# Attention phase: a table of fixed places for the ring units on the tensor engine, in place of a queue with conditions

A Trainium2 kernel in raw Bass, reviewed for correctness before it was run.

## The reference

~~~python
import numpy as np
import jax
import jax.numpy as jnp
def _softmax(x, axis=-1):
    return jax.nn.softmax(x, axis=axis)
def _gelu(x):
    return jax.nn.gelu(x, approximate=True)
def _silu(x):
    return jax.nn.silu(x)
def _sigmoid(x):
    return jax.nn.sigmoid(x)
def _layernorm(x, axis=-1, eps=1e-05):
    m = jnp.mean(x, axis=axis, keepdims=True)
    v = jnp.var(x, axis=axis, keepdims=True)
    return (x - m) / jnp.sqrt(v + eps)
def _scatter_add(tgt, idx, src, axis=0):
    return tgt.at[idx].add(src)
def _segment_sum(src, seg, n):
    return jax.ops.segment_sum(src, seg, n)
kernel_name = 'mk_prb_d1_jaxref_r8_88ab10'
def setup_inputs(seed: int=0):
    np.random.seed(seed)
    _w = jnp.asarray
    def _L0_attn_setup():
        import jax, jax.numpy as jnp
        import numpy as np
        N_HEAD = 16
        D_MODEL = 256
        key = jax.random.key(seed)
        ks = jax.random.split(key, 9)
        B, T, C = (2, 256, D_MODEL)
        s = 1.0 / np.sqrt(C)
        return {'idx': jax.random.normal(ks[0], (B, T, C), dtype=jnp.float32), 'Wq': jax.random.normal(ks[1], (C, C), dtype=jnp.float32) * s, 'bq': jnp.zeros((C,), dtype=jnp.float32), 'Wk': jax.random.normal(ks[2], (C, C), dtype=jnp.float32) * s, 'bk': jnp.zeros((C,), dtype=jnp.float32), 'Wv': jax.random.normal(ks[3], (C, C), dtype=jnp.float32) * s, 'bv': jnp.zeros((C,), dtype=jnp.float32), 'Wo': jax.random.normal(ks[4], (C, C), dtype=jnp.float32) * s, 'bo': jnp.zeros((C,), dtype=jnp.float32)}
    _L0_attn_in = _L0_attn_setup()
    def _L0_ffn_setup():
        import jax, jax.numpy as jnp
        import numpy as np
        NUM_EXPERTS = 8
        TOP_K = 2
        HIDDEN = 256
        INTER = 256
        SWIGLU_LIMIT = 7.0
        BATCH, SEQ = (4, 256)
        key = jax.random.key(seed)
        k0, k1, k2, k3, k4 = jax.random.split(key, 5)
        x = jax.random.normal(k0, (BATCH, SEQ, HIDDEN), jnp.float32)
        Wr = jax.random.normal(k1, (HIDDEN, NUM_EXPERTS), jnp.float32) * 0.02
        Wg = jax.random.normal(k2, (NUM_EXPERTS, HIDDEN, INTER), jnp.float32) * 0.02
        Wu = jax.random.normal(k3, (NUM_EXPERTS, HIDDEN, INTER), jnp.float32) * 0.02
        Wd = jax.random.normal(k4, (NUM_EXPERTS, INTER, HIDDEN), jnp.float32) * 0.02
        return {'hidden_states': x, 'Wr': Wr, 'Wg': Wg, 'Wu': Wu, 'Wd': Wd}
    _L0_ffn_in = _L0_ffn_setup()
    _d = {'L0_attn_idx': _L0_attn_in['idx'], 'L0_attn_Wq': _L0_attn_in['Wq'], 'L0_attn_bq': _L0_attn_in['bq'], 'L0_attn_Wk': _L0_attn_in['Wk'], 'L0_attn_bk': _L0_attn_in['bk'], 'L0_attn_Wv': _L0_attn_in['Wv'], 'L0_attn_bv': _L0_attn_in['bv'], 'L0_attn_Wo': _L0_attn_in['Wo'], 'L0_attn_bo': _L0_attn_in['bo'], 'L0_ffn_Wr': _L0_ffn_in['Wr'], 'L0_ffn_Wg': _L0_ffn_in['Wg'], 'L0_ffn_Wu': _L0_ffn_in['Wu'], 'L0_ffn_Wd': _L0_ffn_in['Wd']}
    _x0 = _d['L0_attn_idx']
    _d['L0_attn_idx'] = jax.random.normal(jax.random.fold_in(jax.random.key(seed), 1), (4, 1024, 256), dtype=_x0.dtype)
    del _x0
    return _d
def reference(L0_attn_idx, L0_attn_Wq, L0_attn_bq, L0_attn_Wk, L0_attn_bk, L0_attn_Wv, L0_attn_bv, L0_attn_Wo, L0_attn_bo, L0_ffn_Wr, L0_ffn_Wg, L0_ffn_Wu, L0_ffn_Wd):
    def _L0_attn_ref(idx, Wq, bq, Wk, bk, Wv, bv, Wo, bo):
        import jax, jax.numpy as jnp
        import numpy as np
        N_HEAD = 16
        D_MODEL = 256
        B, T, C = idx.shape
        hs = C // N_HEAD
        def split_heads(x):
            return x.reshape(B, T, N_HEAD, hs).transpose(0, 2, 1, 3)
        q = split_heads(idx @ Wq + bq)
        k = split_heads(idx @ Wk + bk)
        v = split_heads(idx @ Wv + bv)
        scale = 1.0 / jnp.sqrt(jnp.asarray(hs, dtype=idx.dtype))
        scores = jnp.einsum('bhqd,bhkd->bhqk', q, k) * scale
        causal = jnp.tril(jnp.ones((T, T), dtype=bool))
        scores = jnp.where(causal, scores, -jnp.inf)
        attn = jax.nn.softmax(scores, axis=-1)
        out = jnp.einsum('bhqk,bhkd->bhqd', attn, v)
        out = out.transpose(0, 2, 1, 3).reshape(B, T, C)
        return out @ Wo + bo
    def _L0_ffn_ref(hidden_states, Wr, Wg, Wu, Wd):
        import jax, jax.numpy as jnp
        import numpy as np
        NUM_EXPERTS = 8
        TOP_K = 2
        HIDDEN = 256
        INTER = 256
        SWIGLU_LIMIT = 7.0
        BATCH, SEQ = (4, 256)
        router_logits = jnp.einsum('bsh,he->bse', hidden_states, Wr)
        topk_logits, selected = jax.lax.top_k(router_logits, TOP_K)
        router_probs = jax.nn.softmax(topk_logits, axis=-1)
        out = jnp.zeros_like(hidden_states)
        for e in range(NUM_EXPERTS):
            w_e = jnp.where(selected == e, router_probs, 0.0).sum(axis=-1, keepdims=True)
            g = jnp.einsum('bsh,hi->bsi', hidden_states, Wg[e])
            g = jnp.clip(jax.nn.silu(g), -SWIGLU_LIMIT, SWIGLU_LIMIT)
            u = jnp.einsum('bsh,hi->bsi', hidden_states, Wu[e])
            h = jnp.einsum('bsi,ih->bsh', g * u, Wd[e])
            out = out + h * w_e
        return out
    x = L0_attn_idx
    xn = _layernorm(x, axis=-1)
    x = x + _L0_attn_ref(xn, L0_attn_Wq, L0_attn_bq, L0_attn_Wk, L0_attn_bk, L0_attn_Wv, L0_attn_bv, L0_attn_Wo, L0_attn_bo) + _L0_ffn_ref(xn, L0_ffn_Wr, L0_ffn_Wg, L0_ffn_Wu, L0_ffn_Wd)
    return x
_drawn_inputs = setup_inputs
def setup_inputs(seed=0):
    import zlib
    import numpy as np
    out = dict(_drawn_inputs(seed))
    spreads = {'L0_attn_bq': (0.0, 0.72),
     'L0_attn_bk': (0.0, 0.8),
     'L0_attn_bv': (0.0, 0.1),
     'L0_attn_bo': (0.0, 0.1)}
    factors = {'L0_ffn_Wr': 5.54, 'L0_ffn_Wg': 4.828, 'L0_ffn_Wu': 4.769, 'L0_ffn_Wd': 4.777}
    for name, (base, spread) in spreads.items():
        noise = np.random.default_rng([zlib.crc32(name.encode()), seed]).standard_normal(out[name].shape)
        drawn = base * np.exp(spread * noise) if base else spread * noise
        out[name] = jnp.asarray(drawn.astype(out[name].dtype))
    for name, factor in factors.items():
        out[name] = (out[name] * factor).astype(out[name].dtype)
    return out
~~~

## The kernel before

This version passed the check below.

Parts that the change does not touch are left out, as marked.

~~~python
from contextlib import ExitStack
import numpy as np
import concourse.bass as bass
from concourse import mybir
F32 = mybir.dt.float32
F32R = mybir.dt.float32r
BF16 = mybir.dt.bfloat16
U32 = mybir.dt.uint32
ACT = mybir.ActivationFunctionType
ALU = mybir.AluOpType
AX = mybir.AxisListType
P = 128
B, T, C = 4, 1024, 256
H, D = 16, 16
E, I = 8, 256
EPS = 1e-5
LIMIT = 7.0
MASKED = -1e30
KC = C // P
TILES = B * T // P
SUP = 4
SW = SUP * P
NSUP = TILES // SUP
HG = 4
NG = H // HG
GROUPS = B * NG
GC = HG * D
QT = T // P
SCALE = 1.0 / D ** 0.5
VW = 32
Q_PARTS = [0, 0, 0, 1, 1, 2]
K_PARTS = [0, 1, 2, 0, 1, 0]
PR = D * len(Q_PARTS)
SR = PR + 3
STACKS = NG
MOE_UNROLL = 4
MOE_TILES = -(-((2 * B * T + E * (P - 1)) // P) // MOE_UNROLL) * MOE_UNROLL
ZERO_TILES = 8
def wait(engine, semaphore, value):
    if isinstance(value, int) and value <= 0:
        return
    engine.wait_ge(semaphore, value)
def wait_alone(engine, semaphore, value, passed):
    if isinstance(value, int) and value <= 0:
        return
    engine.wait_ge(semaphore, value)
    engine.sem_inc(passed, 1)
def semaphores(nc, stack, names):
    return [stack.enter_context(nc.semaphore(n)) for n in names.split()]
def setup_phase(nc, m, a):
    with ExitStack() as stack:
        w_raw = stack.enter_context(nc.sbuf_tensor("w_raw", [P, KC, 4 * C + E], F32))
        loaded, built, hi_ready, lo_ready = semaphores(
            nc, stack, "weights_loaded constants_built weights_hi weights_lo")
        block = stack.enter_context(nc.Block())
        rows = lambda w: w.rearrange("(k p) c -> p k c", p=P)
        @block.sync
        def _(sp):
            for w, at in ((a["Wq"], 0), (a["Wk"], C), (a["Wv"], 2 * C), (a["Wr"], 3 * C), (a["Wo"], 3 * C + E)):
                sp.dma_start(w_raw[:, :, at:at + w.shape[1]], rows(w)).then_inc(loaded, 16)
            for n, v in enumerate((a["bq"], a["bk"])):
                sp.dma_start(m["qk_bias"][:, n, :], v.rearrange("(k p) -> p k", p=P),
                             allow_slow_non_contiguous=True).then_inc(loaded, 16)
            for n, v in enumerate((a["bv"], a["bo"])):
                sp.dma_start(m["row_bias"][:, n, :], v.rearrange("(o c) -> o c", o=1).broadcast_to([P, C])).then_inc(loaded, 16)
        @block.scalar
# ... lines 67 to 91 left out
def project_phase(nc, m, x, xn_dram, parts_dram, slots_dram):
    with ExitStack() as stack:
        sb = lambda name, shape, dt=F32: stack.enter_context(nc.sbuf_tensor(name, shape, dt))
        ps = lambda name, shape: stack.enter_context(nc.psum_tensor(name, shape, F32))
# ... lines 96 to 115 left out
        PARTS_STORED = 16 * 3 * len(units)
# ... lines 117 to 144 left out
        def _(act):
# ... lines 146 to 149 left out
            def body(it, last):
                for par in range(2):
                    n = 2 * it + par
                    if not last:
                        root(n + 2, par)
                    if not (last and par):
                        hi(n + 1, 1 - par)
                    for u, (q, k) in enumerate(units):
                        act.wait_ge(qk_in_psum, 4 * n + u + 1)
                        wait(act, stored[par], PARTS_STORED * it)
# ... lines 160 to 166 left out
        def _(dve):
# ... lines 168 to 191 left out
            def body(it, last):
                for par in range(2):
                    n = 2 * it + par
                    if not last:
                        moments(n + 2, par, it + 1)
                    if not (last and par):
                        lo(n + 1, 1 - par)
                    if not last:
                        normalise(n + 2, par, it + 1)
                    for u, (q, k) in enumerate(units):
                        dve.wait_ge(part0_ready, 4 * n + u + 1)
                        wait(dve, part2_ready, 4 * (n - 1))
# ... lines 204 to 221 left out
        def _(pool):
# ... lines 223 to 227 left out
            def body(it, last):
                for par in range(2):
                    n = 2 * it + par
                    wait(pool, stored[par], PARTS_STORED * it)
                    for u, (q, k) in enumerate(units):
                        wait_alone(pool, rest_ready, 4 * n + u + 1, m["passed"])
                        nc.gpsimd.tensor_copy(part[:, par, 1, q, k], rest[:, par, q, k]).then_inc(part1_ready, 1)
# ... lines 235 to 240 left out
        def _(pe):
# ... lines 242 to 251 left out
            def body(it, last):
                for par in range(2):
                    n = 2 * it + par
                    if not (last and par):
                        transposes(n + 1, 1 - par)
                    pe.wait_ge(lo_ready, n + 1)
                    for u, (q, k) in enumerate(units):
                        wait(pe, rest_ready, 4 * n + u - 3)
                        terms = [(w, v, c) for c in range(KC) for w, v in passes(par)]
                        for i, (w, v, c) in enumerate(terms):
                            last_mm = nc.tensor.matmul(ps_qk[:, q, k], w[:, c, q * C + k * P:q * C + (k + 1) * P],
                                                       v[:, par, c], start=(i == 0), stop=(i == len(terms) - 1))
                        last_mm.then_inc(qk_in_psum, 1)
                    for j in range(SUP):
                        wait(pe, v_ready, SUP * n + j - 1)
                        for i, (w, v, c) in enumerate(terms):
                            last_mm = nc.tensor.matmul(ps_v[:, j % 2, :C + E], v[:, par, c, j * P:(j + 1) * P],
                                                       w[:, c, 2 * C:3 * C + E], start=(i == 0), stop=(i == len(terms) - 1))
                        last_mm.then_inc(v_in_psum, 1)
            transposes(0, 0)
            rounds(pe, body)
def route_phase(nc, m):
    with ExitStack() as stack:
        sb = lambda name, shape, dt=F32: stack.enter_context(nc.sbuf_tensor(name, shape, dt))
        ps = lambda name, shape: stack.enter_context(nc.psum_tensor(name, shape, F32))
# ... lines 277 to 310 left out
        def _(dve):
# ... lines 312 to 318 left out
            def best(scores, top, mark):
                link(nc.vector.tensor_reduce(top[:], scores, AX.X, ALU.max))
                link(tt(t0[:], scores, per_tile(top[:]), ALU.is_equal))
                link(tt(t0[:], t0[:], order[:], ALU.mult))
                link(nc.vector.tensor_reduce(pick[:], t0[:], AX.X, ALU.max))
                link(tt(mark[:], t0[:], per_tile(pick[:]), ALU.is_equal))
            dve.wait_ge(built, 4)
# ... lines 326 to 329 left out
            tt(chosen[:], first[:], second[:], ALU.add).then_inc(chosen_ready, 1)
            tt(gap[:], top2[:], top1[:], ALU.subtract).then_inc(gap_ready, 1)
            dve.wait_ge(exp_ready, 1)
            link(ts(total[:], gap[:], 1.0, None, ALU.add))
            link(nc.vector.reciprocal(m["weight"][:, 0], total[:]))
            link(tt(m["weight"][:, 1], gap[:], m["weight"][:, 0], ALU.mult))
            dve.wait_ge(counted, 1)
            link(nc.vector.tensor_copy(scan[:, 0], ps_count[:]))
            at, shift = 0, 1
            while shift < TILES:
                nc.vector.tensor_copy(scan[:, 1 - at, :shift], scan[:, at, :shift])
                link(tt(scan[:, 1 - at, shift:], scan[:, at, shift:], scan[:, at, :TILES - shift], ALU.add))
                at, shift = 1 - at, 2 * shift
            incl = scan[:, at]
            link(ts(need[:], incl[:, TILES - 1], 1.0 / P, (P - 1.0) / P - 0.498, ALU.mult, ALU.add))
            link(nc.vector.tensor_copy(need_int[:], need[:]))
            link(nc.vector.tensor_copy(need[:], need_int[:]))
            link(nc.vector.memset(start[:, 0], 0.0))
            link(nc.vector.tensor_copy(start[:, 0, 1:], need[:, :E - 1]))
            for n, shift in enumerate((1, 2, 4)):
                nc.vector.tensor_copy(start[:, n + 1, :shift], start[:, n, :shift])
                link(tt(start[:, n + 1, shift:], start[:, n, shift:], start[:, n, :E - shift], ALU.add))
            link(tt(t0[:], incl, ps_count[:], ALU.subtract))
            link(tt(t0[:], t0[:], ps_rank[:], ALU.add))
            link(ts(need[:], start[:, 3], float(P), None, ALU.mult))
            link(tt(t0[:], t0[:], per_expert(need[:], TILES), ALU.add))
            for n, mark in enumerate((first, second)):
                link(tt(left[:], t0[:], mark[:], ALU.mult))
                link(nc.vector.tensor_reduce(total[:], left[:], AX.X, ALU.add))
                link(nc.vector.tensor_copy(m["slot"][:, n], total[:]))
            link(tt(number[:], per_expert(start[:, 3], MOE_TILES), number[:], ALU.is_le))
            link(nc.vector.tensor_reduce(owner[:], number[:, :, 1:], AX.X, ALU.add))
            link(nc.vector.tensor_copy(m["owner"][:], owner[:]))
STEPS = [(half, i) for half in range(2) for i in range(4 * (half + 1))]
DIAGONAL = [s for s, (half, i) in enumerate(STEPS) if i >= 4 * half]
LAG = 2
P_SETS = 3
S_BANKS = 3
MAX_UNITS = [(j, h, n) for j in range(QT) for n in (4 if j < 2 else 2 if j < 4 else 1,) for h in range(0, HG, n)]
AHEAD = 3
RING = ([("max", 1, u) for u in range(AHEAD, 14)] + [("rows", 0, 0)]
        + [("max", 1, u) for u in range(14, len(MAX_UNITS))] + [("turn", 1, 0)]
        + [("max", 2, u) for u in range(AHEAD)] + [("rows", 0, 1)])
FIRST_RING = [("max", 0, u) for u in range(len(MAX_UNITS))] + [("turn", 0, 0)] + [("max", 1, u) for u in range(AHEAD)]
RING_AT = {7: RING.index(("rows", 0, 0))}
LAST_RING = [r for r in RING if r[0] == "rows"]
def attention_phase(nc, m, parts_dram, xn_dram, slots_dram):
    with ExitStack() as stack:
        sb = lambda name, shape, dt=F32: stack.enter_context(nc.sbuf_tensor(name, shape, dt))
        ps = lambda name, shape: stack.enter_context(nc.psum_tensor(name, shape, F32))
        prob, heads_out = sb("prob", [P, P_SETS, HG, SW]), sb("heads_out", [P, 2, SW])
        neg_max, max_part = sb("neg_max", [P, 2, HG, QT]), sb("max_part", [HG * QT, 2, 3, P], BF16)
        max_rest, recip = sb("max_rest", [HG * QT, 2, P]), sb("recip", [P, 2, 4, HG])
        ps_ring, ps_s, ps_o = ps("ps_ring", [P, 2, 1024]), ps("ps_s", [P, S_BANKS, SW]), ps("ps_o", [P, SW])
        (scores_done, exp_done, masked, values_done, ring_done, ring_free, split, split_ready, copied, recip_ready,
         v_ready, ones_ready) = semaphores(nc, stack, "scores_done exp_done masked values_done ring_done ring_free "
                               "split split_ready heads_copied recip_ready v_ext_ready ones_ready")
        loaded = semaphores(nc, stack, "stack_loaded_even stack_loaded_odd")
        max_loaded = semaphores(nc, stack, "max_loaded_even max_loaded_odd")
        rows, row_slot = sb("rows", [P, 2, 2, C]), sb("row_slot", [P, 2, 2, 2], U32)
        rows_loaded = semaphores(nc, stack, "rows_loaded_even rows_loaded_odd")
        scattered = semaphores(nc, stack, "scattered_even scattered_odd")
        slot_copied, rows_free = semaphores(nc, stack, "slot_copied rows_free")
        rows_view = xn_dram.rearrange("(n j p) c -> p n j c", p=P, j=2)
        block = stack.enter_context(nc.Block())
        q_stack, k_stack, v_ext, attn = m["q_stack"], m["k_stack"], m["v_ext"], m["attn"]
        view = parts_dram.rearrange("r a b (g h d) t -> a r (b g) d h t", g=NG, d=D)
        LOADS = 16 * 2 * len(Q_PARTS)
        NS = len(STEPS)
        def rounds(engine, body):
            with engine.Fori(0, B - 1) as it:
                for g in range(NG):
                    body(NG * it + g, it, g, False)
            for g in range(NG):
                body(NG * (B - 1) + g, B - 1, g, True)
        def group_pairs(it, g):
            return NG // 2 * it + g // 2
        def ring_units(it, g, last):
            before = len(FIRST_RING) + len(RING) * (NG * it + g)
            units = RING
            if last:
                units = [r for r in RING if g + r[1] < NG]
                before -= sum(q + r[1] >= NG for q in range(g) for r in RING)
            start = (len(FIRST_RING) + len(RING) * g - (sum(q + r[1] >= NG for q in range(g) for r in RING) if last else 0)) % 2
            return [(r, before + v, (start + v) % 2) for v, r in enumerate(units)]
        def score_bank(s, h):
            return (HG * s + h) % S_BANKS
        def width(s):
            half, i = STEPS[s]
            first = max(SW * half, P * i)
            return first, SW * (half + 1) - first
        @block.sync
        def _(sp):
            def load(n, g, buf):
                for which, (stk, parts) in enumerate(((q_stack, Q_PARTS), (k_stack, K_PARTS))):
                    for r, part in enumerate(parts):
                        sp.dma_start(stk[D * r:D * (r + 1), buf], view[which, part, n]).then_inc(loaded[g % 2], 16)
            def max_rows(k2, g):
# ... lines 428 to 431 left out
            def load_rows(n, it, g):
                wait_alone(sp, rows_free, n + 1, m["passed"])
                sp.dma_start(rows[:, g % 2:g % 2 + 1], rows_view[:, bass.ds(n, 1)]).then_inc(rows_loaded[g % 2], 16)
            for n in range(2):
                load(n, n, n)
            load_rows(0, 0, 0)
            max_rows(1, 0)
            def body(n, it, g, last):
                if not (last and g + 2 >= NG):
                    sp.wait_ge(scores_done, len(STEPS) * HG * n + 1)
                    load(n + 2, g, (g + 2) % STACKS)
                if not (last and g + 1 >= NG):
                    load_rows(n + 1, it, g + 1)
                    max_rows(n + 2, g + 1)
            rounds(sp, body)
        @block.gpsimd
        def _(pool):
            def values(n, g):
                nc.gpsimd.tensor_copy(v_ext[:, g % 2, :, :, :D],
                                      m["v_all"][:, n].rearrange("p k (h d) -> p k h d", h=HG)).then_inc(v_ready, 1)
            values(0, 0)
            pool.sem_inc(rows_free, 2)
            def scatter(n, it, g):
                nc.gpsimd.tensor_copy(row_slot[:, g % 2], m["slot"][:, :, bass.ds(2 * n, 2)]).then_inc(slot_copied, 1)
                pool.wait_ge(slot_copied, n + 1)
                wait_alone(pool, rows_loaded[g % 2], 16 * (group_pairs(it, g) + 1), m["passed"])
                for j in range(2):
                    for which in range(2):
                        nc.gpsimd.indirect_dma_start(
                            slots_dram, bass.IndirectOffsetOnAxis(ap=row_slot[:, g % 2, which, j:j + 1], axis=0),
                            rows[:, g % 2, j], None).then_inc(scattered[g % 2], 16)
            def body(n, it, g, last):
                for d, s in enumerate(DIAGONAL):
                    wait_alone(pool, exp_done, S_BANKS + HG * (NS * n + s + 1), m["passed"])
                    block_ = prob[:, s % P_SETS, :, :P]
                    nc.gpsimd.affine_select(out=block_, in_=block_, compare_op=ALU.is_ge, fill=0.0, base=0,
                                            pattern=[[0, HG], [1, P]], channel_multiplier=-1).then_inc(masked, 1)
                    if d == 1 and not (last and g + 1 >= NG):
                        pool.wait_ge(values_done, P_SETS + NS * n)
                        values(n + 1, g + 1)
                    if d == 2:
                        scatter(n, it, g)
                wait_alone(pool, scattered[g % 2], 64 * (group_pairs(it, g) + 1), m["passed"])
                pool.sem_inc(rows_free, 1)
            rounds(pool, body)
        @block.scalar
        def _(act):
            act.sem_inc(exp_done, S_BANKS)
            act.sem_inc(copied, 1)
            def copy_out(n, g, half, at):
                act.wait_ge(values_done, P_SETS + NS * n + (4, NS)[half])
                act.wait_ge(ring_done, at - len(RING))
                nc.scalar.activation(heads_out[:, half], ps_o[:], ACT.Copy).then_inc(copied, 1)
            def body(n, it, g, last):
                for s in range(NS):
                    for h in range(HG):
                        _, w = width(s)
                        U = HG * (NS * n + s) + h
                        act.wait_ge(scores_done, U + 1)
                        if h == 0:
                            act.wait_ge(values_done, NS * n + s + 1)
                        nc.scalar.activation(prob[:, s % P_SETS, h, :w], ps_s[:, score_bank(s, h), :w], ACT.Exp,
                                             scale=SCALE).then_inc(exp_done, 1)
                        if (s, h) == (6, 0):
                            copy_out(n, g, 0, len(FIRST_RING) + len(RING) * n)
                copy_out(n, g, 1, len(FIRST_RING) + len(RING) * n)
            rounds(act, body)
        @block.vector
        def _(dve):
            nc.vector.memset(k_stack[PR:P], 1.0).then_inc(ones_ready, 1)
            def ring(unit, n, it, g, at, slot):
                kind, ahead, u = unit
                dve.wait_ge(ring_done, at + 1)
                gg = g + ahead
                if kind == "max":
                    j, h, heads = MAX_UNITS[u]
                    w = (j + 1) * P
                    stride = 1024 // heads if j else P
                    if heads == 2:
                        stride = 512
                    src = ps_ring[:, slot, :heads * stride].rearrange("p (h w) -> p h w", h=heads)[:, :, :w]
                    nc.vector.tensor_reduce(neg_max[:, gg % 2, h:h + heads, j], src, AX.X, ALU.max,
                                            negate=True).then_inc(ring_free, 1)
                elif kind == "turn":
                    src = ps_ring[:HG * QT, slot, :P]
                    mp, rest = max_part[:, gg % 2], max_rest[:, 0]
                    MP = 4 * (n + ahead)
                    nc.vector.tensor_copy(mp[:, 0], src).then_inc(split, 1)
                    dve.wait_ge(split, MP + 1)
                    nc.vector.tensor_tensor(rest, src, mp[:, 0], ALU.subtract).then_inc(split, 1)
                    dve.wait_ge(split, MP + 2)
                    nc.vector.tensor_copy(mp[:, 1], rest).then_inc(split, 1)
                    dve.wait_ge(split, MP + 3)
                    nc.vector.tensor_tensor(mp[:, 2], rest, mp[:, 1], ALU.subtract).then_inc(split, 1)
                    dve.wait_ge(split, MP + 4)
                    dve.sem_inc(split_ready, 1)
                    dve.sem_inc(ring_free, 1)
                else:
                    src = ps_ring[:, slot, :SW].rearrange("p (j h v) -> p j h v", j=4, h=HG)
                    rc = recip[:, u]
                    nc.vector.reciprocal(rc, src[:, :, :, D]).then_inc(recip_ready, 1)
                    dve.wait_ge(recip_ready, 2 * n + u + 1)
                    dst = attn[:, g, bass.ds(QT * it + 4 * u, 4)].rearrange("p j (h d) -> p j h d", h=HG)
                    nc.vector.tensor_tensor(dst, src[:, :, :, :D], rc.rearrange("p j (h o) -> p j h o", o=1).broadcast_to([P, 4, HG, D]),
                                            ALU.mult).then_inc(ring_free, 1)
            for v, r in enumerate(FIRST_RING):
                ring(r, 0, 0, 0, v, v % 2)
            def body(n, it, g, last):
                for r, at, slot in ring_units(it, g, last):
                    ring(r, n, it, g, at, slot)
            rounds(dve, body)
        @block.tensor
        def _(pe):
            def ring(unit, n, it, g, at, slot):
                kind, ahead, u = unit
                gg = g + ahead
                if kind == "turn":
                    wait(pe, ring_free, at)
                    nc.tensor.transpose(ps_ring[:HG * QT, slot, :P], neg_max[:, gg % 2].rearrange("p h j -> p (h j)"),
                                        m["ident"][:]).then_inc(ring_done, 1)
                    return
                wait(pe, ring_free, at - 1)
                if kind == "rows":
                    pe.wait_ge(copied, 2 * n + u + 2)
                    for j in range(4):
                        last = nc.tensor.transpose(ps_ring[:, slot, P * j:P * (j + 1)],
                                                   heads_out[:, u, P * j:P * (j + 1)], m["ident"][:])
                    last.then_inc(ring_done, 1)
                    return
                j, h0, heads = MAX_UNITS[u]
                if u == 0:
                    pe.wait_ge(loaded[gg % 2], LOADS * (group_pairs(it, gg) + 1))
                buf = gg % STACKS
                stride = P if heads == 4 and j == 0 else 256 if heads == 4 else 512
                for hh in range(heads):
                    q = q_stack[:PR, buf, h0 + hh, P * j:P * (j + 1)]
                    w = (j + 1) * P
                    for c in range(0, w, SW):
                        cw = min(SW, w - c)
                        at_ = hh * stride + c
                        diagonal = c + cw == w
                        nc.tensor.matmul(ps_ring[:, slot, at_:at_ + cw], q, k_stack[:PR, buf, h0 + hh, c:c + cw],
                                         start=True, stop=not diagonal)
                    at_ = hh * stride + w - P
                    last = nc.tensor.matmul(ps_ring[:, slot, at_:at_ + P], m["ident_b"][:], m["mask_b"][:],
                                            start=False, stop=True)
                last.then_inc(ring_done, 1)
            for v, r in enumerate(FIRST_RING):
                ring(r, 0, 0, 0, v, v % 2)
            pe.wait_ge(ones_ready, 1)
            pe.sem_inc(values_done, P_SETS)
            def scores(n, it, g, s, h):
                half, i = STEPS[s]
                first, w = width(s)
                U = HG * (NS * n + s) + h
                if s == 0 and h == 0:
                    pe.wait_ge(max_loaded[g % 2], 48 * (group_pairs(it, g) + 1))
                pe.wait_ge(exp_done, U + 1)
                nc.tensor.matmul(ps_s[:, score_bank(s, h), :w], k_stack[:SR, g % STACKS, h, P * i:P * (i + 1)],
                                 q_stack[:SR, g % STACKS, h, first:first + w], start=True, stop=True).then_inc(scores_done, 1)
            def sums(n, g, s):
                half, i = STEPS[s]
                first, w = width(s)
                pe.wait_ge(exp_done, S_BANKS + HG * (NS * n + s + 1))
                if s in DIAGONAL:
                    pe.wait_ge(masked, len(DIAGONAL) * n + DIAGONAL.index(s) + 1)
                if i == 0:
                    pe.wait_ge(copied, 2 * n + half + 1)
                if s == 0:
                    pe.wait_ge(v_ready, n + 1)
                for h in range(HG):
                    last = nc.tensor.matmul(ps_o[VW * h:VW * (h + 1), first - SW * half:first - SW * half + w],
                                            v_ext[:, g % 2, i, h], prob[:, s % P_SETS, h, :w],
                                            start=(i == 0), stop=(s in (3, NS - 1)))
                last.then_inc(values_done, 1)
            def body(n, it, g, last):
                queue = ring_units(it, g, last)
                def one(n_units=1):
                    for _ in range(n_units):
                        if queue:
                            r, at, slot = queue.pop(0)
                            ring(r, n, it, g, at, slot)
                for s in range(NS + LAG):
                    if s < NS:
                        for h in range(HG):
                            scores(n, it, g, s, h)
                            if h % 2 and queue and (queue[0][0] != ("rows", 0, 0) or s >= 7) and queue[0][0] not in (("turn", 1, 0), ("max", 2, 0), ("rows", 0, 1)):
                                one()
                    if s == NS - 1 and queue and queue[0][0][0] == "turn":
                        one()
                    if s >= LAG:
                        sums(n, g, s - LAG)
                while queue:
                    one()
            rounds(pe, body)
def expert_phase(nc, m, a, slots_dram, y_dram):
    with ExitStack() as stack:
        sb = lambda name, shape, dt=F32: stack.enter_context(nc.sbuf_tensor(name, shape, dt))
        ps = lambda name, shape: stack.enter_context(nc.psum_tensor(name, shape, F32))
        W = 2 * I + C
        w_hi, w_lo, w_raw = sb("we_hi", [P, E, KC, W], F32R), sb("we_lo", [P, E, KC, W], F32R), sb("we_raw", [P, 2, KC, W])
        x_in, y_out = sb("slot_in", [P, MOE_UNROLL, C]), sb("slot_out", [P, MOE_UNROLL, C])
        xt_hi, xt_lo, ht_hi, ht_lo = (sb(n, [P, 2, KC, P], F32R) for n in ("sx_hi", "sx_lo", "sh_hi", "sh_lo"))
        gate, clipped, inner = (sb(n, [P, 2, I]) for n in ("gate", "clipped", "inner"))
        ps_xt, ps_gu, ps_ht, ps_y = (ps(n, [P, 2, 512]) for n in ("ps_sx", "ps_gu", "ps_sh", "ps_y"))
        (w_hi_ready, w_lo_ready, x_turned, x_hi, x_lo, gu_done, gate_ready, clip_ready, inner_ready, h_turned,
         h_hi, h_lo, y_done, y_copied) = semaphores(
            nc, stack, "we_hi_ready we_lo_ready x_turned x_hi x_lo gu_done gate_ready clip_ready inner_ready "
            "h_turned h_hi h_lo y_done y_copied")
        w_loaded = semaphores(nc, stack, "we_loaded_even we_loaded_odd")
        x_loaded = semaphores(nc, stack, " ".join(f"slot_loaded_{r}" for r in range(MOE_UNROLL)))
        y_stored = semaphores(nc, stack, " ".join(f"slot_stored_{r}" for r in range(MOE_UNROLL)))
        block = stack.enter_context(nc.Block())
        x_view = slots_dram.rearrange("(k p) c -> p k c", p=P)
        y_view = y_dram.rearrange("(k p) c -> p k c", p=P)
        ROUNDS = MOE_TILES // MOE_UNROLL
        TURN, GU, HT, DOWN = 1, 2, 3, 4
        def rounds(engine, body):
            body(0, lambda k: 0 <= k)
            body(1, lambda k: 0 <= k)
            with engine.Fori(2, ROUNDS) as it:
                body(it, lambda k: True)
            body(ROUNDS, lambda k: k < MOE_TILES)
        def tiles(it, valid):
            for r in range(MOE_UNROLL):
                k = MOE_UNROLL * it + r
                ok = (lambda back, k=k: valid(k - back) if isinstance(k, int) else True)
                yield k, r, ok
        @block.sync
        def _(sp):
            for e in range(E):
                wait(sp, w_lo_ready, e - 1)
                for w, at in ((a["Wg"], 0), (a["Wu"], I), (a["Wd"], 2 * I)):
                    sp.dma_start(w_raw[:, e % 2, :, at:at + I], w[e].rearrange("(c p) i -> p c i", p=P)).then_inc(w_loaded[e % 2], 16)
            def body(it, valid):
                for k, r, ok in tiles(it, valid):
                    if ok(0):
# ... lines 669 to 708 left out
        def _(pool):
            def body(it, valid):
                for k, r, ok in tiles(it, valid):
                    if ok(GU):
                        j, q = k - GU, (r - GU) % 2
                        pool.wait_ge(gate_ready, j + 1)
                        wait_alone(pool, inner_ready, j - 1, m["passed"])
                        nc.gpsimd.tensor_scalar(clipped[:, q], gate[:, q], LIMIT, -LIMIT, ALU.min, ALU.max).then_inc(clip_ready, 1)
            rounds(pool, body)
        @block.vector
# ... lines 719 to 741 left out
        def _(pe):
            pe.wait_ge(w_lo_ready, E)
            def body(it, valid):
                for k, r, ok in tiles(it, valid):
# ... lines 746 to 752 left out
                    if ok(GU):
# ... lines 754 to 757 left out
                        terms = [(w, v, c) for c in range(KC) for w, v in ((w_hi, xt_hi), (w_hi, xt_lo), (w_lo, xt_hi))]
                        for i, (w, v, c) in enumerate(terms):
                            last = nc.tensor.matmul(ps_gu[:, q], v[:, q, c], w[:, e, c, :2 * I], start=(i == 0), stop=(i == len(terms) - 1))
                        last.then_inc(gu_done, 1)
                    if ok(HT):
# ... lines 763 to 768 left out
                    if ok(DOWN):
# ... lines 770 to 773 left out
                        terms = [(w, v, c) for c in range(KC) for w, v in ((w_hi, ht_hi), (w_hi, ht_lo), (w_lo, ht_hi))]
                        for i, (w, v, c) in enumerate(terms):
                            last = nc.tensor.matmul(ps_y[:, q, :C], v[:, q, c], w[:, e, c, 2 * I:], start=(i == 0), stop=(i == len(terms) - 1))
                        last.then_inc(y_done, 1)
            rounds(pe, body)
def output_phase(nc, m, x, y_dram, out):
    with ExitStack() as stack:
        sb = lambda name, shape, dt=F32: stack.enter_context(nc.sbuf_tensor(name, shape, dt))
        ps = lambda name, shape: stack.enter_context(nc.psum_tensor(name, shape, F32))
# ... lines 783 to 797 left out
        WO = 3 * C + E
# ... lines 799 to 803 left out
        def _(sp):
            def body(it):
                for r in range(2):
                    t = 2 * it + r
                    wait(sp, biased_ready, t - 1)
                    sp.dma_start(x_in[:, r:r + 1], x_view[:, bass.ds(t, 1)]).then_inc(x_loaded[r], 16)
                    if not isinstance(t, int) or t:
                        store(t - 1, 1 - r)
            def store(t, r):
# ... lines 813 to 819 left out
        def _(pool):
            def body(it):
                for r in range(2):
                    t = 2 * it + r
                    wait(pool, result_ready, t - 1)
                    nc.gpsimd.tensor_copy(y_slot[:, r], m["slot"][:, :, bass.ds(t, 1)]).then_inc(slot_ready, 1)
                    wait_alone(pool, slot_ready, t + 1, m["passed"])
                    for which in range(2):
# ... lines 828 to 869 left out
        def _(pe):
            def body(it):
                for r in range(2):
# ... lines 873 to 880 left out
                    terms = [(w, v, c) for c in range(KC) for w, v in ((m["w_hi"], a_hi), (m["w_hi"], a_lo), (m["w_lo"], a_hi))]
                    for i, (w, v, c) in enumerate(terms):
                        last = nc.tensor.matmul(ps_z[:, r, :C], v[:, r, c], w[:, c, WO:WO + C], start=(i == 0), stop=(i == len(terms) - 1))
                    last.then_inc(projected, 1)
            rounds(pe, body)
def program(nc, a, out):
    xn_dram = nc.dram_tensor("xn_scratch", (B * T, C), F32, kind="Internal").ap()
    parts_dram = nc.dram_tensor("parts_scratch", (3, 2, B, C, T), BF16, kind="Internal").ap()
    slots_dram = nc.dram_tensor("slots_scratch", (MOE_TILES * P, C), F32, kind="Internal").ap()
    y_dram = nc.dram_tensor("y_scratch", (MOE_TILES * P, C), F32, kind="Internal").ap()
    with ExitStack() as stack:
        shapes = {
# ... lines 893 to 895 left out
            "attn": ([P, NG, TILES, GC], F32), "logits": ([P, TILES, E], F32),
            "weight": ([P, 2, TILES], F32), "slot": ([P, 2, TILES], U32), "owner": ([P, MOE_TILES], U32),
        }
        m = {n: stack.enter_context(nc.sbuf_tensor(n, sh, dt)) for n, (sh, dt) in shapes.items()}
        m["passed"] = stack.enter_context(nc.semaphore("passed"))
        with ExitStack() as stack2:
            more = {"v_all": ([P, GROUPS, QT, GC], F32), "v_ext": ([P, 2, QT, HG, VW], F32)}
            m.update({n: stack2.enter_context(nc.sbuf_tensor(n, sh, dt)) for n, (sh, dt) in more.items()})
            setup_phase(nc, m, a)
            project_phase(nc, m, a["x"], xn_dram, parts_dram, slots_dram)
            route_phase(nc, m)
            with ExitStack() as stack3:
                more = {"q_stack": ([P, STACKS, HG, T], BF16), "k_stack": ([P, STACKS, HG, T], BF16)}
                m.update({n: stack3.enter_context(nc.sbuf_tensor(n, sh, dt)) for n, (sh, dt) in more.items()})
                attention_phase(nc, m, parts_dram, xn_dram, slots_dram)
        expert_phase(nc, m, a, slots_dram, y_dram)
        output_phase(nc, m, a["x"], y_dram, out)
NAMES = {"x": "L0_attn_idx", "Wq": "L0_attn_Wq", "bq": "L0_attn_bq", "Wk": "L0_attn_Wk", "bk": "L0_attn_bk",
         "Wv": "L0_attn_Wv", "bv": "L0_attn_bv", "Wo": "L0_attn_Wo", "bo": "L0_attn_bo", "Wr": "L0_ffn_Wr",
         "Wg": "L0_ffn_Wg", "Wu": "L0_ffn_Wu", "Wd": "L0_ffn_Wd"}
def kernel(**inputs):
# ... lines 917 to 920 left out
    for short, name in NAMES.items():
        v = np.ascontiguousarray(inputs[name])
        arrays[f"in_{short}"] = v
        a[short] = nc.dram_tensor(f"in_{short}", v.shape, mybir.dt.from_np(v.dtype), kind="ExternalInput").ap()
    out = nc.dram_tensor("out", (B, T, C), F32, kind="ExternalOutput").ap()
# ... lines 926 to 928 left out
~~~

## The change

The tensor engine interleaves the ring work (row maxima of the next group, the turn of those maxima, and the output row transposes) with the score matmuls of the current group. The change computes once, in `RING_PLACE`, behind which step and head each unit is issued, and the loop over scores looks units up by `(s, h)`, with an `"end"` entry for those issued after the last sums. This replaces popping a queue under a list of exceptions. Two unused constants go away and a local in the vector engine's turn is renamed.

~~~diff
--- before.py
+++ after.py
@@ -369,11 +369,16 @@
 AHEAD = 3
 RING = ([("max", 1, u) for u in range(AHEAD, 14)] + [("rows", 0, 0)]
         + [("max", 1, u) for u in range(14, len(MAX_UNITS))] + [("turn", 1, 0)]
         + [("max", 2, u) for u in range(AHEAD)] + [("rows", 0, 1)])
+BEFORE_ROWS = RING.index(("rows", 0, 0))
+ROWS_PLACE = 14
+RING_PLACE = {r: "end" for r in RING}
+for v, r in enumerate(RING[:RING.index(("turn", 1, 0))]):
+    v += ROWS_PLACE - BEFORE_ROWS if v >= BEFORE_ROWS else 0
+    RING_PLACE[r] = (v // 2, 2 * (v % 2) + 1)
+RING_PLACE["turn", 1, 0] = (len(STEPS) - 1, HG - 1)
 FIRST_RING = [("max", 0, u) for u in range(len(MAX_UNITS))] + [("turn", 0, 0)] + [("max", 1, u) for u in range(AHEAD)]
-RING_AT = {7: RING.index(("rows", 0, 0))}
-LAST_RING = [r for r in RING if r[0] == "rows"]
 def attention_phase(nc, m, parts_dram, xn_dram, slots_dram):
     with ExitStack() as stack:
         sb = lambda name, shape, dt=F32: stack.enter_context(nc.sbuf_tensor(name, shape, dt))
         ps = lambda name, shape: stack.enter_context(nc.psum_tensor(name, shape, F32))
@@ -514,17 +519,17 @@
                                             negate=True).then_inc(ring_free, 1)
                 elif kind == "turn":
                     src = ps_ring[:HG * QT, slot, :P]
                     mp, rest = max_part[:, gg % 2], max_rest[:, 0]
-                    MP = 4 * (n + ahead)
+                    before = 4 * (n + ahead)
                     nc.vector.tensor_copy(mp[:, 0], src).then_inc(split, 1)
-                    dve.wait_ge(split, MP + 1)
+                    dve.wait_ge(split, before + 1)
                     nc.vector.tensor_tensor(rest, src, mp[:, 0], ALU.subtract).then_inc(split, 1)
-                    dve.wait_ge(split, MP + 2)
+                    dve.wait_ge(split, before + 2)
                     nc.vector.tensor_copy(mp[:, 1], rest).then_inc(split, 1)
-                    dve.wait_ge(split, MP + 3)
+                    dve.wait_ge(split, before + 3)
                     nc.vector.tensor_tensor(mp[:, 2], rest, mp[:, 1], ALU.subtract).then_inc(split, 1)
-                    dve.wait_ge(split, MP + 4)
+                    dve.wait_ge(split, before + 4)
                     dve.sem_inc(split_ready, 1)
                     dve.sem_inc(ring_free, 1)
                 else:
                     src = ps_ring[:, slot, :SW].rearrange("p (j h v) -> p j h v", j=4, h=HG)
@@ -604,26 +609,22 @@
                                             v_ext[:, g % 2, i, h], prob[:, s % P_SETS, h, :w],
                                             start=(i == 0), stop=(s in (3, NS - 1)))
                 last.then_inc(values_done, 1)
             def body(n, it, g, last):
-                queue = ring_units(it, g, last)
-                def one(n_units=1):
-                    for _ in range(n_units):
-                        if queue:
-                            r, at, slot = queue.pop(0)
-                            ring(r, n, it, g, at, slot)
+                places = {}
+                for r, at, slot in ring_units(it, g, last):
+                    places.setdefault(RING_PLACE[r], []).append((r, at, slot))
+                def ring_behind(place):
+                    for r, at, slot in places.get(place, []):
+                        ring(r, n, it, g, at, slot)
                 for s in range(NS + LAG):
                     if s < NS:
                         for h in range(HG):
                             scores(n, it, g, s, h)
-                            if h % 2 and queue and (queue[0][0] != ("rows", 0, 0) or s >= 7) and queue[0][0] not in (("turn", 1, 0), ("max", 2, 0), ("rows", 0, 1)):
-                                one()
-                    if s == NS - 1 and queue and queue[0][0][0] == "turn":
-                        one()
+                            ring_behind((s, h))
                     if s >= LAG:
                         sums(n, g, s - LAG)
-                while queue:
-                    one()
+                ring_behind("end")
             rounds(pe, body)
 def expert_phase(nc, m, a, slots_dram, y_dram):
     with ExitStack() as stack:
         sb = lambda name, shape, dt=F32: stack.enter_context(nc.sbuf_tensor(name, shape, dt))
~~~

## The check

The check is the build for the chip, then a run in the instruction-level simulator with its race detector on. The run must end, and the outputs must be finite and agree with the reference within bounds. The ways it can end:

A. it passes
B. a data race: two accesses to the same memory (SBUF, PSUM or DRAM) that nothing orders, a PSUM bank conflict among them
C. a semaphore race: a wait that different increments can meet, or an increment or clear that is not ordered with a wait and can change what the wait sees
D. deadlock or hang: instructions wait on each other for ever, whether the build finds the cycle, the simulator stops, or the run times out
E. NaN or inf turns up in an output or on the way
F. wrong values: finite, but they differ from the reference by more than the check allows
G. a read of memory that was never written or still holds another tile's data, or an access out of bounds
H. the build refuses the kernel: no space, an operand or instruction that the hardware rules do not allow, or a check of the builder such as low-precision accumulation
I. the chip stops the program with an error

## The review, before the run

The change touches only the order in which Python emits tensor-engine instructions, plus a rename. The main question is whether the emitted order differs from the version that passed. Every `ring_done` and `ring_free` count in the ring depends on position.

**Sizes.** `MAX_UNITS` has 2 + 4 + 16 = 22 entries. `RING` has 11 max units (3 to 13), `("rows", 0, 0)` at index 11, 8 max units at 12 to 19, the turn at 20, three `("max", 2, u)` at 21 to 23 and `("rows", 0, 1)` at 24. `NS` is 12.

**Old order.** One unit was popped at h = 1 and h = 3.
- Indices 0 to 10 went to (0,1) through (5,1).
- The rows unit was held at (5,3), (6,1) and (6,3), and released at (7,1) by `s >= 7`.
- Indices 12 to 19 took (7,3) through (11,1).
- At (11,3) the head was the turn, which was refused there and popped right after the head loop, before `sums(n, g, 9)`.
- The rest drained at the end.

**New order.** `v += ROWS_PLACE - BEFORE_ROWS if v >= BEFORE_ROWS else 0` adds 3 from index 11 on.
- Index 10 gives (5,1), index 11 becomes 14 and gives (7,1), index 12 gives (7,3), and index 19 becomes 22 and gives (11,1).
- The turn is at `(len(STEPS) - 1, HG - 1)` = (11,3). It follows `scores(…, 11, 3)` and precedes the sums.
- The four others stay `"end"`, appended in ring order.

Every place has h in {1, 3} and s ≤ 11, so `ring_behind((s, h))` reaches each, and no unit is lost or issued twice. The sequence is the same.

**Last trip.** For g = 2, `ring_units` drops the `("max", 2, u)` units; the others keep their places, as before. For g = 3 only the rows units remain. The old queue issued them at (7,1) and at the end, and the table gives the same. g = 0 and 1 are full. `at` and `slot` still come from `ring_units`, so tensor and vector engines agree on counts and slots.

**Ring buffer.** `ps_ring` slots alternate. `wait(pe, ring_free, at - 1)` guards reuse, and the turn waits for `at` because it reads `neg_max`. Both are unchanged. `FIRST_RING` is 26 long and four groups add 100, so slot parity is the same in every trip of the `Fori`.

**Deadlock at the rows unit.** It waits `copied` ≥ 2n + 2. The scalar engine makes the copy for half 0 after exp (6,0). That copy needs the sums of step 3, issued at s = 5, before (7,1). The scores at (7,1) already wait for exp (6,2), which follows the copy. There is no cycle.

**Half 1 rows and `("max", 2, 0)`.** Both remain after all sums, where `values_done` and `loaded` can be met without later tensor work.

**Vector turn.** `before = 4 * (n + ahead)` equals the old `MP`. It is local to `ring`, and the `before` in `ring_units` is a separate local. The waits run from `before + 1` to `before + 4` against four increments per turn. The first turn starts at 0, the turn in group n at 4(n + 1).

**Names.** `RING_AT` and `LAST_RING` have no use in the code shown. The module loop leaks `v` and `r`, but every visible function binds its own. `STEPS` and `HG` are defined above the table. `ring_behind` is called within the same `body` call, so its closure over n, it and g is current.

**Layouts, dtypes, numerics, space.** No operand changes. PSUM use stays at 4 + 3 + 1 banks.

The place that deserves the least trust is the shift of 3 at index 11, together with the turn at (11,3). An error of one there would reorder the ring against the vector engine. The numbers above close it. What remains is a use of a removed constant in lines not shown, which is unlikely.

Chances: A 96%, B 0.5%, C 0.5%, D 1%, E 0.2%, F 0.5%, G 0.3%, H 1%, I 0%.

Forecast: A

## The result

The version passed the check.

## An earlier try

An earlier version of this change deadlocked:

~~~text
DeadlockException: Deadlock detected!
simulate(): machine quiescent with 15 timeline(s) still parked — deadlock:
  core 0 I-10257: parked on DeviceAcquire { device: Engine { engine: DVE, component: WAIT_STAGE }, role: OTHER, parts: DeviceParts { mask: 65535, mode: 0 } }
  core 0 I-1789: parked on SemWait { wait: SyncWait { sync_type: semaphore, id: 142, ant_name: Some("split_ready"), wait_mode: sem_ge_reg, wait_value: None, wait_reg: Some("SP_tmp_1741") }, receive_overhead_ns: 0 }
  core 0 I-2091: parked on SemWait { wait: SyncWait { sync_type: semaphore, id: 136, ant_name: Some("exp_done"), wait_mode: sem_ge_reg, wait_value: None, wait_reg: Some("Pool_tmp_2088") }, receive_overhead_ns: 8 }
  core 0 I-2772: parked on SemWait { wait: SyncWait { sync_type: semaphore, id: 135, ant_name: Some("scores_done"), wait_mode: sem_ge_reg, wait_value: None, wait_reg: Some("Activation_tmp_2769") }, receive_overhead_ns: 8 }
  core 0 I-2774: parked on DeviceAcquire { device: Engine { engine: Activation, component: WAIT_STAGE }, role: OTHER, parts: DeviceParts { mask: 65535, mode: 0 } }
[cut]
~~~

From that version to this one:

~~~diff
--- before.py
+++ after.py
@@ -364,21 +364,24 @@
 DIAGONAL = [s for s, (half, i) in enumerate(STEPS) if i >= 4 * half]
 LAG = 2
 P_SETS = 3
 S_BANKS = 3
 MAX_UNITS = [(j, h, n) for j in range(QT) for n in (4 if j < 2 else 2 if j < 4 else 1,) for h in range(0, HG, n)]
 AHEAD = 3
 RING = ([("max", 1, u) for u in range(AHEAD, 14)] + [("rows", 0, 0)]
         + [("max", 1, u) for u in range(14, len(MAX_UNITS))] + [("turn", 1, 0)]
         + [("max", 2, u) for u in range(AHEAD)] + [("rows", 0, 1)])
+BEFORE_ROWS = RING.index(("rows", 0, 0))
+ROWS_PLACE = 14
 RING_PLACE = {r: "end" for r in RING}
-RING_PLACE.update({r: (v // 2, 2 * (v % 2) + 1) for v, r in enumerate(r for r in RING if r[:2] == ("max", 1))})
-RING_PLACE["rows", 0, 0] = RING_PLACE["max", 1, 14 - 1]
+for v, r in enumerate(RING[:RING.index(("turn", 1, 0))]):
+    v += ROWS_PLACE - BEFORE_ROWS if v >= BEFORE_ROWS else 0
+    RING_PLACE[r] = (v // 2, 2 * (v % 2) + 1)
 RING_PLACE["turn", 1, 0] = (len(STEPS) - 1, HG - 1)
 FIRST_RING = [("max", 0, u) for u in range(len(MAX_UNITS))] + [("turn", 0, 0)] + [("max", 1, u) for u in range(AHEAD)]
 def attention_phase(nc, m, parts_dram, xn_dram, slots_dram):
     with ExitStack() as stack:
         sb = lambda name, shape, dt=F32: stack.enter_context(nc.sbuf_tensor(name, shape, dt))
         ps = lambda name, shape: stack.enter_context(nc.psum_tensor(name, shape, F32))
         prob, heads_out = sb("prob", [P, P_SETS, HG, SW]), sb("heads_out", [P, 2, SW])
         neg_max, max_part = sb("neg_max", [P, 2, HG, QT]), sb("max_part", [HG * QT, 2, 3, P], BF16)
         max_rest, recip = sb("max_rest", [HG * QT, 2, P]), sb("recip", [P, 2, 4, HG])
~~~

## Which parts matter

Each of these was run through the same check:

- the change without its part at lines 518 to 526 (from `MP = 4 * (n + ahead)`) of the kernel before: passed the check

## Why

The tensor engine emits the same sequence as the version that passed. The semaphore waits were already right for that sequence.

**The tool's evidence.** The earlier try deadlocked, and in the code shown its last diff changes only how `RING_PLACE` is filled, with two new constants for that. It numbered the `("max", 1, u)` units alone and set `RING_PLACE["rows", 0, 0] = RING_PLACE["max", 1, 14 - 1]`. Unit 13 has v = 10, so its place is (5, 1), and the rows transpose was issued there too.

**Where that try stops, in code order.**
- The waiter is the tensor engine in the rows unit, after `scores` (5, 1), at `pe.wait_ge(copied, 2 * n + u + 2)`. In its own program, `scores` (5, 2) to (6, 0) and `sums` of step 3 come later. That sum is issued at s = 5 through `sums(n, g, s - LAG)`.
- The holder is the scalar engine. Its half-0 `copy_out` comes after the exp of (6, 0), by `if (s, h) == (6, 0):`.
- That exp waits on scores which the tensor engine has yet to issue. `copy_out` also waits for `values_done`, `P_SETS + NS * n + 4`, which needs the step-3 sums. Neither side can move.

The message agrees. Activation is parked on `scores_done` and Pool on `exp_done`. SP is parked on `split_ready`, which in the code shown only a turn raises. The wait values are not printed and the tensor engine's entry is not among the lines shown, so the first group and place (5, 1) come from the code.

**What holds now.** `v += ROWS_PLACE - BEFORE_ROWS if v >= BEFORE_ROWS else 0` moves index 11 to 14, which is (7, 1). By then `scores` (6, 0) and the step-3 sums are already issued. In the first group `scores` (7, 1) has U = 29 and waits for `exp_done` 30. With the preset of 3, that needs the exps up to (6, 2), the last two of which follow the copy on the scalar engine. The rows unit adds no cycle.

**Order and count.** The places rise with ring index: 0 to 10 end at (5, 1), 11 is at (7, 1), and 12 to 19 run from (7, 3) to (11, 1). The turn is at (11, 3) and four units are at `"end"`. `at` and `slot` come from `ring_units` on both engines, so `wait(pe, ring_free, at - 1)` still matches the vector engine.

**Slips that would break it (not run).** Without the shift, rows would be at (5, 3), still before the step-3 sums, and would deadlock as before. A shift of 5 would put index 19 at (12, 1), which `if s < NS` never reaches. The vector engine would wait for that unit's `ring_done` and the turn for its `ring_free`.

**The rename.** `before = 4 * (n + ahead)` equals the old `MP`. The run with `MP` kept also passed, so the rename plays no part in the result.

**Not settled.** No run tried rows at (6, 1) or (6, 3). By the code these avoid the cycle, so (7, 1) is a safe place but not shown to be the only one.

## On a chip

No run on a chip is shown, so a stall at the rows unit or any gain in time is open. The PSUM skill page says that two engines in one bank and quadrant at once raise an error and return wrong data; by the code, each `ps_ring` slot has its own two banks and is handed over through `ring_done` and `ring_free`.

## The review in hindsight

The forecast was right. The deciding step was to write out both orders index by index and then check the rows unit against its producer: the copy follows the exp of (6, 0) and needs the step-3 sums, both issued before (7, 1). The same check, applied to (5, 1), gives the deadlock of the earlier try. The review also named the shift at index 11 as the place to distrust, and that is where the two tries differ.

One sentence is too broad: "An error of one there would reorder the ring against the vector engine." For the shift it is wrong: a shift of 2 or 4 keeps the places in ring order. For the turn it can hold: one step early, at (10, 3), the turn would be issued before index 19. With a shift of 4, the last `("max", 1, u)` unit shares (11, 3) with the turn, and `places.setdefault(RING_PLACE[r], []).append((r, at, slot))` keeps them in sequence. Two dangers of a wrong shift are a place before the producer's inputs, which hangs, and a place past s = 11, which drops the unit. The parenthesised condition `s >= 7` in the old queue marked the first of these.

## What to carry to other kernels

When a queue with conditions becomes a table of fixed places, list the emitted order under both, index by index, the last trips included. For each unit that waits on another engine, find what that engine needs from the issuing engine and check that the place comes after it in program order. A unit can keep its rank in the sequence and still deadlock, as the earlier try did, because it was issued too early relative to other work on the same engine.
